# A change to a kernel

A Trainium2 kernel in Tile for eight cores. Each change is traced through the code before it is run; then its result is given, and at the end why.

## The inputs

From the reference program:

~~~python
kernel_name = 'mk_seq_postln_d1_jaxref_r8_811099'
~~~

The reference program's inputs, by name, type and shape, before any split over the cores:

~~~text
L0_attn_x: bfloat16 [8, 512, 128]
L0_attn_proj_mat: bfloat16 [8, 128]
L0_attn_Wq: bfloat16 [128, 128]
L0_attn_bq: bfloat16 [128]
L0_attn_Wk: bfloat16 [128, 128]
L0_attn_bk: bfloat16 [128]
L0_attn_Wv: bfloat16 [128, 128]
L0_attn_bv: bfloat16 [128]
L0_attn_Wo: bfloat16 [128, 128]
L0_attn_bo: bfloat16 [128]
L0_ffn_W1: bfloat16 [8, 128, 512]
L0_ffn_b1: bfloat16 [8, 512]
L0_ffn_W2: bfloat16 [8, 512, 128]
L0_ffn_b2: bfloat16 [8, 128]
L0_ffn_Wr: bfloat16 [128, 8]
L0_ffn_br: bfloat16 [8]
~~~

## The kernel

This version passes the check below.

~~~python
import contextlib
import math
import concourse.bass as bass
import concourse.tile as tile
from concourse import mybir
F32 = mybir.dt.float32
F16 = mybir.dt.float16
BF16 = mybir.dt.bfloat16
I16 = mybir.dt.int16
ALU = mybir.AluOpType
ACTF = mybir.ActivationFunctionType
ENG = mybir.EngineType
MAGIC = 12582912.0
TURN = 65536.0
P_SCALE = 4096.0
Q_SCALE = TURN / (2.0 * math.pi * math.sqrt(8.0)) / P_SCALE
EPS = 1e-5
ORDER = """
sh00:A sh01:A sq00:D ss00:A sq01:G ss01:A ps02:P wm00:P sh02:A ps03:P wm01:P sh03:A sq02:D ss02:A sq03:D ss03:A ps12:P wm02:P
sh12:A ps10:P po0:P sh10:A sq12:D wm03:P ss12:A sq10:D ss10:A oT0:D ps11:P py0:P wm12:P sh11:A bn0:D ps13:P ag0:D wm10:P ss11:A
sq11:D ad0:G pw0:G sh13:A wm11:P ps23:P ss13:A lg0:D sq13:G m80:D x10:D sh23:A mk0:D ps21:P nb0:D pT0:P wm13:P th0:A sq23:D x1T0:A
po1:P sh21:A r0:D ss23:A rB00:P sq21:D rB01:P ss21:A oT1:D ps22:P xr00:D py1:P prT0:P sh22:A ps32:P xr01:D w100:P rT0:A w102:P
ss22:A sq22:G re00:D res0:P w105:P re02:A ps20:P bn1:D w200:P re05:A ag1:D w107:P ad1:G w101:P sh20:A pw1:G re07:D w205:P re01:A
w104:P sq20:G w202:P lg1:D re04:D ss20:A w103:P w106:P sh32:A w207:P m81:D x11:D w201:P re03:A nb1:D po2:P sq32:G mk1:D re06:D
th1:A ss32:A w203:P r1:D oT2:D w206:P w204:P py2:P pT1:P b20:D rB10:P bn2:D x1T1:A rB11:P a20:D ag2:D ps30:P xr10:D d20:G ad2:G
ps31:P p20:G sh30:A prT1:P xr11:D w111:P pw2:G rT1:A w113:P ss30:A re11:D w116:P sq30:G re13:A ps33:P y0:D w112:P re16:A lg2:D
w114:P m82:D x12:D res1:P sh33:A w213:P re14:D w216:P re12:A w115:P sq33:G mk2:D pT2:P nb2:D w214:P sh31:A re15:D w117:P x1T2:A
w110:P th2:A re17:D w212:P sq31:G ss31:A w215:P w211:P re10:A r2:D rB20:P ss33:A rB21:P xr20:D w210:P w217:P po3:P xr21:D b21:D
w123:P oT3:D w126:P a21:D re23:A w124:P d21:G re26:D py3:P p21:G prT2:P re24:A w125:P bn3:D rT2:A w120:P y1:D re25:A w121:P ag3:D
re20:D res2:P ad3:G w224:P re21:A pw3:G w122:P w225:P re22:D w127:P w221:P re27:A w226:P lg3:D m83:D w223:P x13:D w220:P nb3:D
mk3:D pT3:P w222:P th3:A x1T3:D w227:P r3:D rB31:P b22:D prT3:P rB30:P a22:D xr31:D rT3:A d22:G p22:G xr30:D w136:P w134:P re36:A
y2:D w130:P re34:D res3:P re30:A w131:P w236:P re31:D w132:P w137:P re32:A w234:P re37:D w135:P w231:P re35:A w133:P w237:P re33:D
w230:P w232:P w235:P w233:P b23:D a23:D d23:G p23:G y3:D
"""
def input_shard_spec():
    return {"L0_attn_x": (("core_a", "core_b", "hbm"), None, None)}
def kernel(tc, ins, outs):
    nc = tc.nc
    out = outs[0]
    I = {k.split("_", 1)[1]: v for k, v in ins.items()}
    groups = [list(range(8))]
    es = contextlib.ExitStack()
    with es:
        cp = es.enter_context(tc.sbuf_pool(name="const", bufs=1))
        fp = es.enter_context(tc.sbuf_pool(name="feat", bufs=3))
        wp = es.enter_context(tc.sbuf_pool(name="work", bufs=2))
        hp = es.enter_context(tc.sbuf_pool(name="hid", bufs=8))
        pf = es.enter_context(tc.psum_pool(name="pf", bufs=2))
        kpools = contextlib.ExitStack()
        pk = kpools.enter_context(tc.psum_pool(name="pk", bufs=2))
        psm = kpools.enter_context(tc.psum_pool(name="pks", bufs=1))
        x_sb = cp.tile([128, 4, 128], BF16, name="x_sb")
        nc.sync.dma_start(out=x_sb[:], in_=I["attn_x"][0].rearrange("(p t) d -> p t d", t=4))
        w_sb = cp.tile([128, 4, 128], BF16, name="w_sb")
        nc.scalar.dma_start(out=w_sb[:, 0, :], in_=I["attn_Wk"][:, :])
        prep = cp.tile([64, 128], BF16, name="prep")
        nc.sync.dma_start(out=prep[:], in_=I["attn_proj_mat"][:, :].unsqueeze(0).broadcast_to([8, 8, 128]))
        nc.scalar.preload_act_table_set("silu_and_others")
        ident = cp.tile([128, 128], BF16, name="ident")
        nc.gpsimd.memset(ident[:], 1.0)
        nc.gpsimd.affine_select(out=ident[:], in_=ident[:], pattern=[[-1, 128]], compare_op=ALU.is_equal, fill=0.0, base=0, channel_multiplier=1)
        rows = cp.tile([1, 4, 128], BF16, name="rows")
        nc.gpsimd.dma_start(out=rows[:, 0, :], in_=I["attn_bk"][:].unsqueeze(0))
        mask = cp.tile([64, 8], F32, name="mask")
        nc.gpsimd.memset(mask[:], P_SCALE)
        nc.gpsimd.affine_select(out=mask[:], in_=mask[:], pattern=[[-8, 8]], compare_op=ALU.is_ge, fill=0.0, base=0, channel_multiplier=1)
        nc.gpsimd.affine_select(out=mask[:], in_=mask[:], pattern=[[8, 8]], compare_op=ALU.is_ge, fill=0.0, base=7, channel_multiplier=-1)
        nc.sync.dma_start(out=w_sb[:, 1, :], in_=I["attn_Wv"][:, :])
        for i, n in ((1, "attn_bq"), (3, "attn_bo"), (2, "attn_bv")):
            nc.sync.dma_start(out=rows[:, i, :], in_=I[n][:].unsqueeze(0))
        for i, n in ((2, "attn_Wq"), (3, "attn_Wo")):
            nc.sync.dma_start(out=w_sb[:, i, :], in_=I[n][:, :])
        w1 = cp.tile([128, 8, 512], BF16, name="w1")
        w1r = cp.tile([127, 8, 512], BF16, name="w1r")
        w2 = cp.tile([128, 8, 4, 128], BF16, name="w2")
        b2 = cp.tile([8, 128], BF16, name="b2")
        wr = cp.tile([128, 8], BF16, name="wr")
        nc.sync.dma_start(out=wr[:], in_=I["ffn_Wr"][:, :])
        brb = cp.tile([128, 8], BF16, name="brb")
        nc.sync.dma_start(out=brb[:], in_=I["ffn_br"][:].unsqueeze(0).broadcast_to([128, 8]))
        nc.sync.dma_start(out=w1[0:127], in_=I["ffn_W1"][:, 0:127, :].rearrange("e d h -> d e h"))
        nc.sync.dma_start(out=w1r[:], in_=I["ffn_W1"][:, 127, :].unsqueeze(0).broadcast_to([127, 8, 512]))
        nc.sync.dma_start(out=w1[127:128], in_=I["ffn_b1"][:, :].unsqueeze(0))
        nc.sync.dma_start(out=w2[:], in_=I["ffn_W2"][:, :, :].rearrange("e (p c) d -> p e c d", c=4))
        nc.sync.dma_start(out=b2[:], in_=I["ffn_b2"][:, :])
        kT = cp.tile([128, 2, 512], F16, name="kT")
        qT = cp.tile([128, 2, 512], F16, name="qT")
        bdp = cp.tile([128, 8, 128], BF16, name="bdp")
        ones = cp.tile([1, 128], BF16, name="ones")
        wsrc = cp.tile([128, 256], BF16, name="wsrc")
        nc.vector.memset(wsrc[:], 1.0)
        nc.vector.memset(bdp[64:128], MAGIC / 64)
        nc.vector.memset(ones[:], 1.0)
        nc.vector.memset(kT[64:128], 1.0)
        nc.gpsimd.memset(qT[64:128], 1.0)
        mhalf = cp.tile([128, 128], F16, name="mhalf")
        nc.gpsimd.memset(mhalf[:], -0.5)
        pw = cp.tile([128, 1], F32, name="pw")
        nc.gpsimd.memset(pw[:], -0.5)
        x1t = cp.tile([128, 4, 128], F16, name="x1t")
        nc.gpsimd.memset(x1t[:], 1.0)
        kvpad = cp.tile([128, 2, 4, 4, 32], F16, name="kvpad")
        nc.gpsimd.memset(kvpad[:].rearrange("p a b c d -> p (a b c d)"), 0.0)
        cen = cp.tile([128, 128], BF16, name="cen")
        nc.gpsimd.tensor_scalar(out=cen[:], in0=ident[:], scalar1=-1.0 / 128, scalar2=None, op0=ALU.add)
        xin = cp.tile([128, 136], F16, name="xin")
        nc.gpsimd.tensor_copy(out=xin[:, 0:128], in_=ident[:])
        ident16 = xin[:, 0:128]
        woT = cp.tile([128, 136], F16, name="woT")
        xb = cp.tile([128, 4, 128], F16, name="xb")
        xT = cp.tile([128, 4, 128], BF16, name="xT")
        wT = cp.tile([128, 4, 128], BF16, name="wT")
        xTf = xT[:].rearrange("p t q -> p (t q)")
        v_sb = cp.tile([128, 4, 128], F16, name="v_sb")
        sin_s = 2.0 * math.pi / TURN
        half_s = math.pi / TURN
        def sines(ps, n, s_out, u_out, sq):
            w = ps[:].bitcast(I16).rearrange("p (n two) -> p n two", two=2)[:, :, 0]
            hs = wp.tile([128, 1024], F16, name="hs", tag="hs", bufs=4)
            nc.scalar.activation(hs[:, 0:n], w, ACTF.Sin, scale=half_s)
            nc.scalar.activation(s_out, w, ACTF.Sin, scale=sin_s)
            sq.tensor_tensor(out=u_out, in0=hs[:, 0:n], in1=hs[:, 0:n], op=ALU.mult)
        def new_feat():
            return fp.tile([128, 2048], F16, name="fs", tag="fs"), fp.tile([128, 2048], F16, name="fu", tag="fu")
        def project_first(a):
            ps = pk.tile([64, 128], F32, name="pj", tag="kf")
            nc.tensor.matmul(ps[:], wT[:, 0, 64 * a : 64 * a + 64], xTf[:, 0:128], start=True, stop=False)
            nc.tensor.matmul(ps[:], rows[:, 0, 64 * a : 64 * a + 64], ones[:], start=False, stop=True)
            if a == 0:
                nc.scalar.activation(kT[0:64, a, 0:128], ps[:], ACTF.Copy, scale=Q_SCALE)
            else:
                nc.vector.tensor_scalar(out=kT[0:64, a, 0:128], in0=ps[:], scalar1=Q_SCALE, scalar2=None, op0=ALU.mult)
        def project(tgt, wi, bi, a, lo):
            ps = pf.tile([64, 512], F32, name="pj", tag="f")
            nc.tensor.matmul(ps[:, lo:512], wT[:, wi, 64 * a : 64 * a + 64], xTf[:, lo:512], start=True, stop=True)
            nc.vector.tensor_scalar(out=tgt[0:64, a, lo:512], in0=ps[:, lo:512], scalar1=Q_SCALE, scalar2=bias[:, 2 * bi + a : 2 * bi + a + 1], op0=ALU.mult, op1=ALU.add)
        with tc.manual_schedule(engines={ENG.PE, ENG.Activation, ENG.DVE}):
            hot = psm.tile([128, 256], F32, name="hot", tag="misc")
            def heat(n):
                for _ in range(n):
                    nc.tensor.matmul(hot[:], wsrc[:, 0:128], wsrc[:], start=True, stop=True)
            heat(9)
            ptt = psm.tile([128, 8, 128], BF16, name="ptt", tag="kv")
            pt, pt2 = ptt[:, 0:4, :], ptt[:, 4:8, :]
            for t in range(4):
                nc.tensor.transpose(pt[:, t, :], x_sb[:, t, :], ident[:])
            nc.tensor.transpose(pt2[:, 0, :], w_sb[:, 0, :], ident[:])
            heat(2)
            nc.vector.tensor_copy(out=xT[:, 0:1, :], in_=pt[:, 0:1, :])
            nc.scalar.copy(out=wT[:, 0, :], in_=pt2[:, 0, :])
            for j in range(8):
                if j % 3 != 2:
                    nc.vector.tensor_scalar(out=bdp[0:64, j, :], in0=prep[:], scalar1=mask[:, j : j + 1], scalar2=None, op0=ALU.mult)
                else:
                    nc.scalar.activation(bdp[0:64, j, :], prep[:], ACTF.Copy, scale=mask[:, j : j + 1])
            project_first(0)
            project_first(1)
            heat(3)
            nc.vector.tensor_copy(out=xT[:, 1:4, :], in_=pt[:, 1:4, :])
            KF = [new_feat() for _ in range(3)]
            KF.append(None)
            def kmm(ps, t, a, hh):
                nc.tensor.matmul(ps, kT[:, a, 128 * t : 128 * t + 128], bdp[:, 4 * hh : 4 * hh + 4, :], start=True, stop=True)
            def kunit(u):
                ps = pk.tile([128, 1024], F32, name="ps", tag="kf")
                for hh in range(2):
                    kmm(ps[:, 512 * hh : 512 * hh + 512], u // 2, u % 2, hh)
                return ps
            def ksines(u, ps):
                if u // 2 == 3 and u % 2 == 0:
                    KF[3] = new_feat()
                sl = slice(1024 * (u % 2), 1024 * (u % 2) + 1024)
                sines(ps, 1024, KF[u // 2][0][:, sl], KF[u // 2][1][:, sl], nc.vector)
            u0 = []
            for hh in range(2):
                ps = pf.tile([128, 512], F32, name="psf", tag="f")
                kmm(ps[:], 0, 0, hh)
                u0.append(ps)
            KP = {1: kunit(1)}
            for hh in range(2):
                sl = slice(512 * hh, 512 * hh + 512)
                sines(u0[hh], 512, KF[0][0][:, sl], KF[0][1][:, sl], nc.vector)
            pj = pk.tile([128, 1024], F32, name="pj", tag="kf")
            for i in range(2):
                for a in range(2):
                    nc.tensor.matmul(pj[0:64, 2 * i + a : 2 * i + a + 1], rows[:, i, 64 * a : 64 * a + 64], ones[:, 0:1], start=True, stop=True)
            nc.tensor.matmul(pj[:, 4:5], rows[:, 3, :], ones[:, 0:1], start=True, stop=True)
            for a in range(2):
                nc.tensor.matmul(pj[0:64, 512 * a + 128 : 512 * a + 512], wT[:, 0, 64 * a : 64 * a + 64], xTf[:, 128:512], start=True, stop=True)
            bias = cp.tile([64, 4], F32, name="bias")
            nc.vector.tensor_scalar(out=bias[:], in0=pj[0:64, 0:4], scalar1=Q_SCALE, scalar2=None, op0=ALU.mult)
            bocol = cp.tile([128, 1], F32, name="bocol")
            nc.vector.tensor_copy(out=bocol[:], in_=pj[:, 4:5])
            for a in range(2):
                nc.vector.tensor_scalar(out=kT[0:64, a, 128:512], in0=pj[0:64, 512 * a + 128 : 512 * a + 512], scalar1=Q_SCALE, scalar2=bias[:, a : a + 1], op0=ALU.mult, op1=ALU.add)
            for i in (1, 2, 3):
                nc.tensor.transpose(pt2[:, i, :], w_sb[:, i, :], ident[:])
            nc.vector.tensor_copy(out=wT[:, 1:3, :], in_=pt2[:, 1:3, :])
            nc.vector.tensor_copy(out=woT[:, 0:128], in_=pt2[:, 3, :])
            heat(4)
            KP[2] = kunit(2)
            ksines(1, KP[1])
            pv = pf.tile([128, 4, 128], F32, name="pv", tag="f")
            for t in range(4):
                nc.tensor.matmul(pv[:, t, :], xT[:, t, :], wT[:, 1, :], start=True, stop=False, skip_group_check=True)
                nc.tensor.matmul(pv[:, t, :], ones[:], rows[:, 2, :], start=False, stop=True, skip_group_check=True)
            nc.vector.tensor_copy(out=v_sb[:], in_=pv[:])
            KP[3] = kunit(3)
            ksines(2, KP[2])
            heat(4)
            KP[4] = kunit(4)
            kv = psm.tile([128, 2, 128], F32, name="kv", tag="kv")
            def kvmm(u):
                t, a = u // 2, u % 2
                if a == 0:
                    nc.tensor.matmul(kv[:, 0, :], mhalf[:], v_sb[:, t, :], start=(t == 0), stop=False, skip_group_check=True)
                for h in range(8 * a, 8 * a + 8):
                    for c, f in ((0, KF[t][1]), (1, KF[t][0])):
                        nc.tensor.matmul(kv[:, c, 8 * h : 8 * h + 8], f[:, 128 * h : 128 * h + 128], v_sb[:, t, 8 * h : 8 * h + 8],
                                         start=False, stop=(u == 7 or u == 6), skip_group_check=True)
            def router_fold():
                pw3 = pf.tile([128, 8], F32, name="pw3", tag="f")
                nc.tensor.matmul(pw3[:], cen[:], wr[:], start=True, stop=True)
                nc.vector.tensor_copy(out=xin[:, 128:136], in_=pw3[:])
            def router_fold2():
                pw4 = pf.tile([128, 8], F32, name="pw4", tag="f")
                nc.tensor.matmul(pw4[:], w_sb[:, 3, :], xin[:, 128:136], start=True, stop=True)
                nc.vector.tensor_copy(out=woT[:, 128:136], in_=pw4[:])
            def qmm(t, q):
                ps = pf.tile([128, 512], F32, name="psf", tag="f")
                for j in range(4):
                    nc.tensor.matmul(ps[:, 128 * j : 128 * j + 128], bdp[:, 4 * (q % 2) + j, :], qT[:, q // 2, 128 * t : 128 * t + 128], start=True, stop=True)
                return ps
            P = {}
            for u in range(8):
                if 2 <= u <= 6:
                    ksines(u + 1, KP[u + 1])
                if u == 6:
                    for q in range(2):
                        P[0, q] = qmm(0, q)
                heat(4 if u > 0 else 2)
                kvmm(u)
                if 1 <= u <= 3:
                    KP[u + 4] = kunit(u + 4)
                if u in (1, 2):
                    project(qT, 2, 1, u - 1, 0)
                if u == 2:
                    router_fold()
                    nc.vector.tensor_scalar(out=xb[:].rearrange("p t q -> p (t q)"), in0=xTf, scalar1=bocol[:], scalar2=None, op0=ALU.add)
                if u == 3:
                    router_fold2()
                if 3 <= u <= 6:
                    e = 2 * (u - 3)
                    nc.vector.tensor_tensor(out=w1[0:127, e : e + 2], in0=w1[0:127, e : e + 2], in1=w1r[:, e : e + 2], op=ALU.subtract)
            kvc = cp.tile([128, 128], F16, name="kvc")
            for c, sc in ((0, 4.0 / 128), (1, 1.0 / 128)):
                dst = bass.AP(tensor=kvpad[:].tensor, offset=kvpad[:, c, 0, 0, 0:8].offset, ap=[kvpad[:].ap[0], [128, 4], [40, 4], [1, 8]])
                nc.vector.tensor_scalar(out=dst, in0=kv[:, c, :].rearrange("p (g j d) -> p g j d", g=4, j=4), scalar1=sc, scalar2=None, op0=ALU.mult)
            nc.vector.tensor_scalar(out=kvc[:], in0=kv[:, 0, :], scalar1=4.0 / 128, scalar2=None, op0=ALU.mult)
        kpools.close()
        pz_pool = es.enter_context(tc.psum_pool(name="pz", bufs=3))
        patt = es.enter_context(tc.psum_pool(name="patt", bufs=2))
        pacc = es.enter_context(tc.psum_pool(name="pacc", bufs=1))
        T = {}
        OPS = {}
        def op(f):
            OPS[f.__name__] = f
            return f
        def fkey(t):
            if ("fs", t) not in T:
                T["fs", t], T["fu", t] = new_feat()
            return T["fs", t], T["fu", t]
        def phase(t, q):
            w = T["ps", t, q][:].bitcast(I16).rearrange("p (n two) -> p n two", two=2)[:, :, 0]
            return w, slice(512 * q, 512 * q + 512)
        @op
        def ps(e, t, q):
            T["ps", t, q] = qmm(t, q)
        @op
        def sh(e, t, q):
            T["hs", t, q] = wp.tile([128, 512], F16, name="hs5", tag="hs5", bufs=5)
            nc.scalar.activation(T["hs", t, q][:], phase(t, q)[0], ACTF.Sin, scale=half_s)
        @op
        def ss(e, t, q):
            w, sl = phase(t, q)
            nc.scalar.activation(fkey(t)[0][:, sl], w, ACTF.Sin, scale=sin_s)
        @op
        def sq(e, t, q):
            e.tensor_tensor(out=fkey(t)[1][:, 512 * q : 512 * q + 512], in0=T["hs", t, q][:], in1=T["hs", t, q][:], op=ALU.mult)
        @op
        def wm(e, t, q):
            pw_ = pz_pool.tile([128, 512], F32, name="warmq", tag="pz")
            nc.tensor.matmul(pw_[:], mhalf[:], fkey(t)[0][:, 512 * q : 512 * q + 512], start=True, stop=True)
        def copy(e, out, in_):
            if e is nc.scalar:
                e.copy(out=out, in_=in_)
            else:
                e.tensor_copy(out=out, in_=in_)
        @op
        def po(e, t):
            fs, fu = fkey(t)
            p = T["po", t] = patt.tile([128, 128], F32, name="po", tag="att")
            for j in range(4):
                for c, f in ((0, fu), (1, fs)):
                    for g in range(4):
                        h = 4 * g + j
                        nc.tensor.matmul(p[32 * g : 32 * g + 32, :], kvpad[:, c, g, j, :], f[:, 128 * h : 128 * h + 128],
                                         start=(j == 0 and c == 0), stop=False, skip_group_check=True)
            for g in range(4):
                nc.tensor.matmul(p[32 * g : 32 * g + 32, :], kvc[:, 32 * g : 32 * g + 32], mhalf[:], start=False, stop=True, skip_group_check=True)
        @op
        def oT(e, t):
            T["oT", t] = wp.tile([128, 128], F16, name="oT")
            copy(e, T["oT", t][:], T["po", t][:])
        @op
        def py(e, t):
            p = T["py", t] = patt.tile([128, 136], F32, name="py", tag="att")
            nc.tensor.matmul(p[:], xb[:, t, :], xin[:], start=True, stop=False)
            nc.tensor.matmul(p[:], T["oT", t][:], woT[:], start=False, stop=True)
        def bn_(t, k, src):
            T["st", t, k] = wp.tile([128, 6], F32, name="st")
            nc.vector.bn_stats(out=T["st", t, k][:], in_=src)
        def ag_(t, k):
            T["mv", t, k] = wp.tile([128, 2], F32, name="mv", bufs=4)
            nc.vector.bn_aggr(out=T["mv", t, k][:], in_=T["st", t, k][:])
        def ad_(t, k):
            T["rs", t, k] = wp.tile([128, 1], F32, name="rs", bufs=4)
            nc.gpsimd.tensor_scalar(out=T["rs", t, k][:], in0=T["mv", t, k][:, 1:2], scalar1=EPS, scalar2=None, op0=ALU.add)
        def pw_(t, k):
            nc.gpsimd.tensor_tensor(out=T["rs", t, k][:], in0=T["rs", t, k][:], in1=pw[:], op=ALU.pow)
        def norm(t, k, dst, src):
            nc.vector.tensor_scalar(out=dst, in0=src, scalar1=T["mv", t, k][:, 0:1], scalar2=T["rs", t, k][:], op0=ALU.subtract, op1=ALU.mult)
        OPS["bn"] = lambda e, t: bn_(t, 0, T["py", t][:, 0:128])
        OPS["ag"] = lambda e, t: ag_(t, 0)
        OPS["ad"] = lambda e, t: ad_(t, 0)
        OPS["pw"] = lambda e, t: pw_(t, 0)
        OPS["b2"] = lambda e, t: bn_(t, 1, T["acc", t][:])
        OPS["a2"] = lambda e, t: ag_(t, 1)
        OPS["d2"] = lambda e, t: ad_(t, 1)
        OPS["p2"] = lambda e, t: pw_(t, 1)
        @op
        def lg(e, t):
            T["lg", t] = wp.tile([128, 8], F32, name="lg")
            nc.vector.scalar_tensor_tensor(out=T["lg", t][:], in0=T["py", t][:, 128:136], scalar=T["rs", t, 0][:], in1=brb[:], op0=ALU.mult, op1=ALU.add)
        @op
        def x1(e, t):
            T["x1", t] = wp.tile([128, 128], F16, name="x1", bufs=3)
            norm(t, 0, T["x1", t][:], T["py", t][:, 0:128])
        @op
        def pT(e, t):
            T["pT", t] = patt.tile([128, 128], F16, name="pT", tag="att")
            nc.tensor.transpose(T["pT", t][:], T["x1", t][:], ident16)
        @op
        def x1T(e, t):
            copy(e, x1t[0:127, t, :], T["pT", t][0:127, :])
        @op
        def m8(e, t):
            T["m8", t] = wp.tile([128, 8], F32, name="m8")
            nc.vector.max(out=T["m8", t][:], in_=T["lg", t][:])
        @op
        def nb(e, t):
            T["nb", t] = wp.tile([128, 1], F32, name="nb")
            m = T["m8", t]
            nc.vector.tensor_scalar(out=T["nb", t][:], in0=m[:, 0:1], scalar1=m[:, 1:2], scalar2=-0.5, op0=ALU.add, op1=ALU.mult)
        @op
        def mk(e, t):
            T["mk", t] = wp.tile([128, 8], F32, name="mk")
            nc.vector.tensor_scalar(out=T["mk", t][:], in0=T["lg", t][:], scalar1=T["m8", t][:, 1:2], scalar2=0.5, op0=ALU.is_ge, op1=ALU.mult)
        @op
        def th(e, t):
            T["th", t] = wp.tile([128, 8], F32, name="th")
            nc.scalar.activation(T["th", t][:], T["lg", t][:], ACTF.Tanh, bias=T["nb", t][:])
        @op
        def r(e, t):
            T["r", t] = wp.tile([128, 8], F16, name="r")
            nc.vector.scalar_tensor_tensor(out=T["r", t][:], in0=T["th", t][:], scalar=1.0, in1=T["mk", t][:], op0=ALU.add, op1=ALU.mult)
        @op
        def rB(e, t, h):
            p = T["rB", t, h] = pz_pool.tile([128, 4, 128], F32, name="rB", tag="pz")
            for k in range(4):
                i = 4 * h + k
                nc.tensor.matmul(p[:, k, :], T["r", t][:, i : i + 1].broadcast_to([128, 128]), ident16, start=True, stop=True)
        @op
        def xr(e, t, h):
            if ("xr", t) not in T:
                T["xr", t] = wp.tile([128, 8, 128], F16, name="xr")
            nc.vector.tensor_tensor(out=T["xr", t][:, 4 * h : 4 * h + 4, :], in0=T["rB", t, h][:],
                                    in1=x1t[:, t, :].unsqueeze(1).broadcast_to([128, 4, 128]), op=ALU.mult)
        @op
        def prT(e, t):
            T["prT", t] = patt.tile([8, 128], F16, name="prT", tag="att")
            nc.tensor.transpose(T["prT", t][:], T["r", t][:], ident16)
        @op
        def rT(e, t):
            T["rT", t] = wp.tile([8, 128], F16, name="rT")
            copy(e, T["rT", t][:], T["prT", t][:])
        @op
        def res(e, t):
            T["acc", t] = pacc.tile([128, 128], F32, name="acc", tag="acc")
            T["left", t] = 8
            nc.tensor.matmul(T["acc", t][:], ident16, T["x1", t][:], start=True, stop=False, skip_group_check=True)
            nc.tensor.matmul(T["acc", t][:], T["rT", t][:], b2[:], start=False, stop=False, skip_group_check=True)
        @op
        def w1_(e, t, i):
            p = T["pz", t, i] = pz_pool.tile([128, 512], F32, name="pz", tag="pz")
            for c in range(4):
                lw = w1[:, i, :].rearrange("p (h c) -> p c h", c=4)[:, c, :]
                nc.tensor.matmul(p[:, 128 * c : 128 * c + 128], lw, T["xr", t][:, i, :], start=True, stop=True)
        @op
        def re(e, t, i):
            ht = T["ht", t, i] = hp.tile([128, 512], BF16, name="ht", tag="ht")
            if e is nc.scalar:
                e.activation(ht[:], T["pz", t, i][:], ACTF.Relu)
            else:
                e.tensor_scalar(out=ht[:], in0=T["pz", t, i][:], scalar1=0.0, scalar2=None, op0=ALU.max)
        @op
        def w2_(e, t, i):
            T["left", t] -= 1
            for c in range(4):
                nc.tensor.matmul(T["acc", t][:], T["ht", t, i][:, 128 * c : 128 * c + 128], w2[:, i, c, :], start=False,
                                 stop=(c == 3 and T["left", t] == 0), skip_group_check=True)
        OPS["w1"], OPS["w2"] = OPS["w1_"], OPS["w2_"]
        @op
        def y(e, t):
            yt = wp.tile([128, 128], BF16, name="y")
            norm(t, 1, yt[:], T["acc", t][:])
            every = T["every", t]
            inc = cc.remote_dma_broadcast_einops(every[:], yt[:], remote_sem=cc.sems[t], repeat="R p f -> S p R f")
            cc.wait_inc(cc.sems[t], inc, acquire=[every[:]])
            nc.sync.dma_start(out=out[:, :, :].rearrange("r (p t) d -> p t r d", t=4)[:, t], in_=every[:])
        T["ps", 0, 0], T["ps", 0, 1] = P[0, 0], P[0, 1]
        engine = {"P": nc.tensor, "A": nc.scalar, "D": nc.vector, "G": nc.gpsimd}
        for t in range(4):
            T["every", t] = cp.tile([128, 8, 128], BF16, name=f"every{t}")
        cc = es.enter_context(tc.collective(replica_groups=groups, shared_outs=[T["every", t][:] for t in range(4)], sems=4))
        with tc.manual_schedule(engines={ENG.PE, ENG.Activation, ENG.DVE, ENG.Pool}):
            for word in ORDER.split():
                name, e = word.split(":")
                base = next(k for k in sorted(OPS, key=len, reverse=True) if name.startswith(k) and name[len(k) :].isdigit())
                OPS[base](engine[e], *[int(c) for c in name[len(base) :]])
~~~

## The check

Each version is built for the chip and then run in the instruction-level simulator with its race detector on. The run must end, and the outputs must be finite and agree with the reference within bounds. A version can fail by a data race, a semaphore race, a deadlock, NaN or inf, wrong values, a read of memory that it has not written, or a refusal by the build. The simulator fills memory that was never written with NaN and refuses most reads of bytes that still belong to an earlier tile. Tile gives a tile its slot at its first write; tiles of one tag take their slots in the order in which the code first writes them, while other ready work may be reordered; a deadlock over slots is found when the kernel is built.

## Change 1, to the kernel above

~~~diff
--- before.py
+++ after.py
@@ -16,7 +16,7 @@
 Q_SCALE = TURN / (2.0 * math.pi * math.sqrt(8.0)) / P_SCALE
 EPS = 1e-5
 ORDER = """
-sh00:A sh01:A sq00:D ss00:A sq01:G ss01:A ps02:P wm00:P sh02:A ps03:P wm01:P sh03:A sq02:D ss02:A sq03:D ss03:A ps12:P wm02:P
+sh00:A sh01:A sq00:D ss00:A sq01:G ss01:A ps02:P km7:P kv0:D kv1:D wm00:P sh02:A ps03:P wm01:P sh03:A sq02:D ss02:A sq03:D ss03:A ps12:P wm02:P
 sh12:A ps10:P po0:P sh10:A sq12:D wm03:P ss12:A sq10:D ss10:A oT0:D ps11:P py0:P wm12:P sh11:A bn0:D ps13:P ag0:D wm10:P ss11:A
 sq11:D ad0:G pw0:G sh13:A wm11:P ps23:P ss13:A lg0:D sq13:G m80:D x10:D sh23:A mk0:D ps21:P nb0:D pT0:P wm13:P th0:A sq23:D x1T0:A
 po1:P sh21:A r0:D ss23:A rB00:P sq21:D rB01:P ss21:A oT1:D ps22:P xr00:D py1:P prT0:P sh22:A ps32:P xr01:D w100:P rT0:A w102:P
@@ -46,9 +46,9 @@
         wp = es.enter_context(tc.sbuf_pool(name="work", bufs=2))
         hp = es.enter_context(tc.sbuf_pool(name="hid", bufs=8))
         pf = es.enter_context(tc.psum_pool(name="pf", bufs=2))
+        patt = es.enter_context(tc.psum_pool(name="patt", bufs=1))
         kpools = contextlib.ExitStack()
         pk = kpools.enter_context(tc.psum_pool(name="pk", bufs=2))
-        psm = kpools.enter_context(tc.psum_pool(name="pks", bufs=1))
         x_sb = cp.tile([128, 4, 128], BF16, name="x_sb")
         nc.sync.dma_start(out=x_sb[:], in_=I["attn_x"][0].rearrange("(p t) d -> p t d", t=4))
         w_sb = cp.tile([128, 4, 128], BF16, name="w_sb")
@@ -122,41 +122,45 @@
             sq.tensor_tensor(out=u_out, in0=hs[:, 0:n], in1=hs[:, 0:n], op=ALU.mult)
         def new_feat():
             return fp.tile([128, 2048], F16, name="fs", tag="fs"), fp.tile([128, 2048], F16, name="fu", tag="fu")
-        def project_first(a):
-            ps = pk.tile([64, 128], F32, name="pj", tag="kf")
-            nc.tensor.matmul(ps[:], wT[:, 0, 64 * a : 64 * a + 64], xTf[:, 0:128], start=True, stop=False)
-            nc.tensor.matmul(ps[:], rows[:, 0, 64 * a : 64 * a + 64], ones[:], start=False, stop=True)
+        def project_first(a, ps):
+            nc.tensor.matmul(ps, wT[:, 0, 64 * a : 64 * a + 64], xTf[:, 0:128], start=True, stop=False)
+            nc.tensor.matmul(ps, rows[:, 0, 64 * a : 64 * a + 64], ones[:], start=False, stop=True)
             if a == 0:
-                nc.scalar.activation(kT[0:64, a, 0:128], ps[:], ACTF.Copy, scale=Q_SCALE)
+                nc.scalar.activation(kT[0:64, a, 0:128], ps, ACTF.Copy, scale=Q_SCALE)
             else:
-                nc.vector.tensor_scalar(out=kT[0:64, a, 0:128], in0=ps[:], scalar1=Q_SCALE, scalar2=None, op0=ALU.mult)
+                nc.vector.tensor_scalar(out=kT[0:64, a, 0:128], in0=ps, scalar1=Q_SCALE, scalar2=None, op0=ALU.mult)
         def project(tgt, wi, bi, a, lo):
             ps = pf.tile([64, 512], F32, name="pj", tag="f")
             nc.tensor.matmul(ps[:, lo:512], wT[:, wi, 64 * a : 64 * a + 64], xTf[:, lo:512], start=True, stop=True)
             nc.vector.tensor_scalar(out=tgt[0:64, a, lo:512], in0=ps[:, lo:512], scalar1=Q_SCALE, scalar2=bias[:, 2 * bi + a : 2 * bi + a + 1], op0=ALU.mult, op1=ALU.add)
         with tc.manual_schedule(engines={ENG.PE, ENG.Activation, ENG.DVE}):
-            hot = psm.tile([128, 256], F32, name="hot", tag="misc")
+            hot = patt.tile([128, 256], F32, name="hot", tag="att1")
             def heat(n):
                 for _ in range(n):
                     nc.tensor.matmul(hot[:], wsrc[:, 0:128], wsrc[:], start=True, stop=True)
             heat(9)
-            ptt = psm.tile([128, 8, 128], BF16, name="ptt", tag="kv")
-            pt, pt2 = ptt[:, 0:4, :], ptt[:, 4:8, :]
+            pt = patt.tile([128, 4, 128], BF16, name="pt", tag="att0")
+            ptw = pk.tile([128, 128], BF16, name="ptw", tag="kf")
             for t in range(4):
                 nc.tensor.transpose(pt[:, t, :], x_sb[:, t, :], ident[:])
-            nc.tensor.transpose(pt2[:, 0, :], w_sb[:, 0, :], ident[:])
+            nc.tensor.transpose(ptw[:], w_sb[:, 0, :], ident[:])
             heat(2)
             nc.vector.tensor_copy(out=xT[:, 0:1, :], in_=pt[:, 0:1, :])
-            nc.scalar.copy(out=wT[:, 0, :], in_=pt2[:, 0, :])
+            nc.scalar.copy(out=wT[:, 0, :], in_=ptw[:])
             for j in range(8):
                 if j % 3 != 2:
                     nc.vector.tensor_scalar(out=bdp[0:64, j, :], in0=prep[:], scalar1=mask[:, j : j + 1], scalar2=None, op0=ALU.mult)
                 else:
                     nc.scalar.activation(bdp[0:64, j, :], prep[:], ACTF.Copy, scale=mask[:, j : j + 1])
-            project_first(0)
-            project_first(1)
+            pj0 = pk.tile([64, 2, 512], F32, name="pj0", tag="kf")
+            project_first(0, pj0[:, 0, 0:128])
+            project_first(1, pj0[:, 1, 0:128])
+            for a in range(2):
+                nc.tensor.matmul(pj0[:, 1, 256 + a : 257 + a], rows[:, 0, 64 * a : 64 * a + 64], ones[:, 0:1], start=True, stop=True)
             heat(3)
             nc.vector.tensor_copy(out=xT[:, 1:4, :], in_=pt[:, 1:4, :])
+            bias = cp.tile([64, 4], F32, name="bias")
+            nc.vector.tensor_scalar(out=bias[:, 0:2], in0=pj0[:, 1, 256:258], scalar1=Q_SCALE, scalar2=None, op0=ALU.mult)
             KF = [new_feat() for _ in range(3)]
             KF.append(None)
             def kmm(ps, t, a, hh):
@@ -180,36 +184,35 @@
             for hh in range(2):
                 sl = slice(512 * hh, 512 * hh + 512)
                 sines(u0[hh], 512, KF[0][0][:, sl], KF[0][1][:, sl], nc.vector)
-            pj = pk.tile([128, 1024], F32, name="pj", tag="kf")
-            for i in range(2):
-                for a in range(2):
-                    nc.tensor.matmul(pj[0:64, 2 * i + a : 2 * i + a + 1], rows[:, i, 64 * a : 64 * a + 64], ones[:, 0:1], start=True, stop=True)
-            nc.tensor.matmul(pj[:, 4:5], rows[:, 3, :], ones[:, 0:1], start=True, stop=True)
+            pj = pk.tile([64, 2, 512], F32, name="pj", tag="kf")
             for a in range(2):
-                nc.tensor.matmul(pj[0:64, 512 * a + 128 : 512 * a + 512], wT[:, 0, 64 * a : 64 * a + 64], xTf[:, 128:512], start=True, stop=True)
-            bias = cp.tile([64, 4], F32, name="bias")
-            nc.vector.tensor_scalar(out=bias[:], in0=pj[0:64, 0:4], scalar1=Q_SCALE, scalar2=None, op0=ALU.mult)
+                nc.tensor.matmul(pj[:, a, 128:512], wT[:, 0, 64 * a : 64 * a + 64], xTf[:, 128:512], start=True, stop=True)
+                nc.vector.tensor_scalar(out=kT[0:64, a, 128:512], in0=pj[:, a, 128:512], scalar1=Q_SCALE, scalar2=bias[:, a : a + 1], op0=ALU.mult, op1=ALU.add)
+            pt2 = patt.tile([128, 3, 128], BF16, name="pt2", tag="att0")
+            for i in (1, 2, 3):
+                nc.tensor.transpose(pt2[:, i - 1, :], w_sb[:, i, :], ident[:])
+            heat(2)
+            KP[2] = kunit(2)
+            nc.vector.tensor_copy(out=wT[:, 1:3, :], in_=pt2[:, 0:2, :])
+            nc.vector.tensor_copy(out=woT[:, 0:128], in_=pt2[:, 2, :])
+            ksines(1, KP[1])
+            pb = pf.tile([128, 8], F32, name="pb", tag="f")
+            for a in range(2):
+                nc.tensor.matmul(pb[0:64, a : a + 1], rows[:, 1, 64 * a : 64 * a + 64], ones[:, 0:1], start=True, stop=True)
+            nc.tensor.matmul(pb[:, 2:3], rows[:, 3, :], ones[:, 0:1], start=True, stop=True)
             bocol = cp.tile([128, 1], F32, name="bocol")
-            nc.vector.tensor_copy(out=bocol[:], in_=pj[:, 4:5])
-            for a in range(2):
-                nc.vector.tensor_scalar(out=kT[0:64, a, 128:512], in0=pj[0:64, 512 * a + 128 : 512 * a + 512], scalar1=Q_SCALE, scalar2=bias[:, a : a + 1], op0=ALU.mult, op1=ALU.add)
-            for i in (1, 2, 3):
-                nc.tensor.transpose(pt2[:, i, :], w_sb[:, i, :], ident[:])
-            nc.vector.tensor_copy(out=wT[:, 1:3, :], in_=pt2[:, 1:3, :])
-            nc.vector.tensor_copy(out=woT[:, 0:128], in_=pt2[:, 3, :])
-            heat(4)
-            KP[2] = kunit(2)
-            ksines(1, KP[1])
             pv = pf.tile([128, 4, 128], F32, name="pv", tag="f")
             for t in range(4):
                 nc.tensor.matmul(pv[:, t, :], xT[:, t, :], wT[:, 1, :], start=True, stop=False, skip_group_check=True)
                 nc.tensor.matmul(pv[:, t, :], ones[:], rows[:, 2, :], start=False, stop=True, skip_group_check=True)
+            nc.vector.tensor_scalar(out=bias[:, 2:4], in0=pb[0:64, 0:2], scalar1=Q_SCALE, scalar2=None, op0=ALU.mult)
+            nc.vector.tensor_copy(out=bocol[:], in_=pb[:, 2:3])
             nc.vector.tensor_copy(out=v_sb[:], in_=pv[:])
             KP[3] = kunit(3)
             ksines(2, KP[2])
             heat(4)
             KP[4] = kunit(4)
-            kv = psm.tile([128, 2, 128], F32, name="kv", tag="kv")
+            kv = patt.tile([128, 2, 128], F32, name="kv", tag="att0")
             def kvmm(u):
                 t, a = u // 2, u % 2
                 if a == 0:
@@ -238,6 +241,8 @@
                 if u == 6:
                     for q in range(2):
                         P[0, q] = qmm(0, q)
+                if u == 7:
+                    break
                 heat(4 if u > 0 else 2)
                 kvmm(u)
                 if 1 <= u <= 3:
@@ -252,15 +257,11 @@
                 if 3 <= u <= 6:
                     e = 2 * (u - 3)
                     nc.vector.tensor_tensor(out=w1[0:127, e : e + 2], in0=w1[0:127, e : e + 2], in1=w1r[:, e : e + 2], op=ALU.subtract)
-            kvc = cp.tile([128, 128], F16, name="kvc")
-            for c, sc in ((0, 4.0 / 128), (1, 1.0 / 128)):
-                dst = bass.AP(tensor=kvpad[:].tensor, offset=kvpad[:, c, 0, 0, 0:8].offset, ap=[kvpad[:].ap[0], [128, 4], [40, 4], [1, 8]])
-                nc.vector.tensor_scalar(out=dst, in0=kv[:, c, :].rearrange("p (g j d) -> p g j d", g=4, j=4), scalar1=sc, scalar2=None, op0=ALU.mult)
-            nc.vector.tensor_scalar(out=kvc[:], in0=kv[:, 0, :], scalar1=4.0 / 128, scalar2=None, op0=ALU.mult)
         kpools.close()
         pz_pool = es.enter_context(tc.psum_pool(name="pz", bufs=3))
-        patt = es.enter_context(tc.psum_pool(name="patt", bufs=2))
         pacc = es.enter_context(tc.psum_pool(name="pacc", bufs=1))
+        kvc = cp.tile([128, 128], F16, name="kvc")
+        slots, held = [1, 0], {}
         T = {}
         OPS = {}
         def op(f):
@@ -273,6 +274,22 @@
         def phase(t, q):
             w = T["ps", t, q][:].bitcast(I16).rearrange("p (n two) -> p n two", two=2)[:, :, 0]
             return w, slice(512 * q, 512 * q + 512)
+        def attps(shape, dt, name):
+            k = slots.pop(0)
+            held[name] = k
+            return patt.tile(shape, dt, name=name, tag=f"att{k}")
+        def done(name):
+            slots.append(held.pop(name))
+        @op
+        def km(e, u):
+            kvmm(u)
+        @op
+        def kv_(e, c):
+            dst = bass.AP(tensor=kvpad[:].tensor, offset=kvpad[:, c, 0, 0, 0:8].offset, ap=[kvpad[:].ap[0], [128, 4], [40, 4], [1, 8]])
+            nc.vector.tensor_scalar(out=dst, in0=kv[:, c, :].rearrange("p (g j d) -> p g j d", g=4, j=4), scalar1=(1.0 if c else 4.0) / 128, scalar2=None, op0=ALU.mult)
+            if c == 0:
+                nc.vector.tensor_scalar(out=kvc[:], in0=kv[:, 0, :], scalar1=4.0 / 128, scalar2=None, op0=ALU.mult)
+        OPS["kv"] = kv_
         @op
         def ps(e, t, q):
             T["ps", t, q] = qmm(t, q)
@@ -299,7 +316,7 @@
         @op
         def po(e, t):
             fs, fu = fkey(t)
-            p = T["po", t] = patt.tile([128, 128], F32, name="po", tag="att")
+            p = T["po", t] = attps([128, 128], F32, "po%d" % t)
             for j in range(4):
                 for c, f in ((0, fu), (1, fs)):
                     for g in range(4):
@@ -312,9 +329,10 @@
         def oT(e, t):
             T["oT", t] = wp.tile([128, 128], F16, name="oT")
             copy(e, T["oT", t][:], T["po", t][:])
+            done("po%d" % t)
         @op
         def py(e, t):
-            p = T["py", t] = patt.tile([128, 136], F32, name="py", tag="att")
+            p = T["py", t] = attps([128, 136], F32, "py%d" % t)
             nc.tensor.matmul(p[:], xb[:, t, :], xin[:], start=True, stop=False)
             nc.tensor.matmul(p[:], T["oT", t][:], woT[:], start=False, stop=True)
         def bn_(t, k, src):
@@ -346,13 +364,15 @@
         def x1(e, t):
             T["x1", t] = wp.tile([128, 128], F16, name="x1", bufs=3)
             norm(t, 0, T["x1", t][:], T["py", t][:, 0:128])
+            done("py%d" % t)
         @op
         def pT(e, t):
-            T["pT", t] = patt.tile([128, 128], F16, name="pT", tag="att")
+            T["pT", t] = attps([128, 128], F16, "pT%d" % t)
             nc.tensor.transpose(T["pT", t][:], T["x1", t][:], ident16)
         @op
         def x1T(e, t):
             copy(e, x1t[0:127, t, :], T["pT", t][0:127, :])
+            done("pT%d" % t)
         @op
         def m8(e, t):
             T["m8", t] = wp.tile([128, 8], F32, name="m8")
@@ -388,12 +408,13 @@
                                     in1=x1t[:, t, :].unsqueeze(1).broadcast_to([128, 4, 128]), op=ALU.mult)
         @op
         def prT(e, t):
-            T["prT", t] = patt.tile([8, 128], F16, name="prT", tag="att")
+            T["prT", t] = attps([8, 128], F16, "prT%d" % t)
             nc.tensor.transpose(T["prT", t][:], T["r", t][:], ident16)
         @op
         def rT(e, t):
             T["rT", t] = wp.tile([8, 128], F16, name="rT")
             copy(e, T["rT", t][:], T["prT", t][:])
+            done("prT%d" % t)
         @op
         def res(e, t):
             T["acc", t] = pacc.tile([128, 128], F32, name="acc", tag="acc")
~~~

### Trace

1. Hunks in order.
 - ORDER: `km7:P kv0:D kv1:D` inserted after `ps02:P`.
 - Pools: `patt` moves ahead of `pk` with bufs=1 and tags att0/att1; `psm` goes.
 - `project_first` takes a PSUM slice. `hot` goes to att1, `pt` to att0, `ptw` to kf; new `pj0` in kf; `bias[:, 0:2]` written early.
 - `pj` becomes [64, 2, 512]; `pt2` goes to att0; new `pb` in tag f; `bias[:, 2:4]` and `bocol` come from it; `kv` to att0.
 - Loop breaks at u == 7; the `kvpad`/`kvc` writes leave the first block for op `kv_`, and the last `kvmm` for op `km`.
 - `attps`/`done` choose the tag for po, py, pT, prT.

2. PSUM space. First phase: pf 2 banks, patt att0 + att1 = 2, pk two slots of 4 KiB = 4; eight in all. After `kpools.close()`: pf 2, patt 2, pz 3, pacc 1; eight again. `patt` sits below `pk` and stays open, so `kv` may outlive the close. The sum fits exactly.

3. Tag kf in write order: ptw, pj0, KP1, pj, KP2, KP3... KP1 needs ptw released; its only reader is `nc.scalar.copy(out=wT[:, 0, :], in_=ptw[:])`, traced earlier. pj needs pj0 released; its readers are the Copy on ACT, the `tensor_scalar` for a = 1 and the `bias[:, 0:2]` write, all earlier. Does KP2 deadlock, since `KP[2] = kunit(2)` stands before `ksines(1, KP[1])`? KP1's PSUM readers are two ACT Sin instructions. ACT reaches them after the u0 sines and needs no PE work past `kunit(2)`; their `hs` tile is the third of four buffers. DVE ahead of the u = 1 square waits only on `pj` and `pt2`, whose PE writes precede `kunit(2)`. No cycle forms.

4. pj0 in banks. It is [64, 2, 512] F32: index a is one 2 KiB bank. `project_first(0, ...)` fills bank 0, read by ACT; `project_first(1, ...)` fills bank 1 columns 0:128, read by DVE. Then columns 256 and 257 of bank 1 get `start=True` matmuls. The Trainium skill's PSUM page says such a start clears written-bits over the bank but not data, and the 0:128 group had already closed with `stop=True`. Column 257's start clears the bit of 256, whose value stays, and nothing accumulates on it. DVE's read of 0:128 against PE's write in the same bank is ordered by the tracked bank dependency, so neither values nor a collision go wrong here.

5. bias by index. Old: column 2i+a from rows i. New: columns 0,1 from `rows[:, 0, ...]` in pj0, columns 2,3 from `rows[:, 1, ...]` in `pb[0:64, 0:2]`. kT uses `bias[:, a : a + 1]`, after the first write. `project(qT, 2, 1, u - 1, 0)` reads columns 2 and 3 at u = 1 and 2, after the second write. `bocol` comes from `pb[:, 2:3]`, rows 3 = bo, and is first read at u == 2. Every column has a writer in time.

6. pj and the new loop. For a = 0 PE writes bank 0 columns 128:512, DVE reads it; for a = 1 PE writes bank 1. Overlap of DVE on bank 0 with PE on bank 1 is on different banks. kT columns 128:512 are written before `kunit(2)` (t = 1, columns 128:256) in the trace.

7. att0: pt, pt2, kv. pt's readers are the copies to `xT[:, 0:1]` and `xT[:, 1:4]`, both traced before pt2's first transpose. pt2 is [128, 3, 128] with index i-1: Wv at 0, Wq at 1, Wo at 2. The copies `wT[:, 1:3] <- pt2[:, 0:2]` and `woT <- pt2[:, 2]` match. `pv` reads `wT[:, 1]` after that copy. kv's first write is in kvmm(0), later still. pt2's transposes wait for DVE, which at that point waits on nothing later on PE.

8. Tag f: u0[0], u0[1], pb, pv, then project/router tiles. pb waits for u0[0], read only by ACT sines already traced. At u = 1 the next `project` tile needs pb free; its two DVE readers stand before `v_sb`'s copy. Closed. pb itself gets three start matmuls on disjoint columns; data survive each clear.

9. Loop end. At u = 5, ksines(6) makes KF[3]; at u = 6, ksines(7) reads KP[7], qmm fills P[0,0] and P[0,1], kvmm(6) runs. At u = 7, `break`: only heat and kvmm(7) were left for that trip, as projections stop at 2 and `w1` updates at 6. Nothing else is lost.

10. Does the kv accumulation survive the pause? Between kvmm(6) and km7 PE writes only pf (ps02); kv's bank att0 gets no other start. The first `start=(t == 0)` cleared the bank's bits and half 1 was filled by overwrite, so km7 (h = 8..15, t = 3) adds correctly.

11. Word parsing. `km7` matches "km" with "7"; `kv0` cannot match "kv_" and matches "kv" with "0". `kv_(e, 0)` scales by 4/128 and also writes kvc; c = 1 scales by 1/128. All equal the removed code. kvpad and kvc are first read in po0, after kv0 and kv1.

12. Feature slots, three per tag. KF[3] takes KF[0]'s; fkey(0), made at sq00, takes one of KF[1], KF[2], read only by kvmm(2..5) in block one. fkey(1) takes the other. fkey(2), first written around ss23/sq23, needs KF[3], whose last reader km7 stands far earlier. No wait looks forward.

13. Attention slots by hand, `slots = [1, 0]`. po0 takes 1 (hot's last heat is at u = 6); oT0 leaves [0, 1]. py0 takes 0 (kv, last read by kv1, earlier); x10 leaves [1, 0]. pT0 takes 1; x1T0 leaves [0, 1]. po1 takes 0; oT1 leaves [1, 0]; py1 takes 1; prT0 takes 0, list empty; rT0 leaves [0]; x11 leaves [0, 1]. po2 takes 0; oT2 gives [1, 0]; py2 takes 1; pT1 takes 0, empty; x1T1 gives [0]; prT1 takes 0; rT1 gives [0]; x12 gives [0, 1]. pT2 takes 0; x1T2 gives [1, 0]; po3 takes 1; oT3 gives [0, 1]; py3 takes 0; prT2 takes 1; rT2 gives [1]; x13 gives [1, 0]; pT3 takes 1; x1T3 gives [0, 1]; prT3 takes 0. `pop` never meets an empty list.

14. Is `done` in x1 too early, given that lg also reads py? lg0, lg1, lg2 and lg3 each stand before their x1 in ORDER, as do the bn ops. So every new tile's predecessor has all its readers earlier in the trace, and no slot wait can point forward.

15. Operands: DVE and ACT read bf16 or F32 PSUM, write SBUF; Pool gets nothing from PSUM. SBUF gains nothing: bias, bocol and kvc only move.

16. Weighing: the riskiest access is `km7` writing kv after the pools change; `patt` being opened before `kpools` closes it, and py0 taking att0 only after kv1 settles the reuse. No fault was found; the forecast is a pass, with leftover doubt over the builder's treatment of slots across the two schedule blocks.

Verdict before the run: it passes the check (chance of passing: 88 in 100).

### Result

The version passed the check.

## Why change 1 passed

A near version deadlocked:

~~~text
concourse.bass_interp.DeadlockException: Deadlock detected!
Tile prT_983 (needed by I-984, InstMatmult from kernel.py::405) is waiting for a slot of tag 'att0' of pool 'patt' (bufs=1); all of that tag's slots are held by py_940.
If the tiles on a line above must be live at the same time, raise bufs= for their tag or give some of them another tag.
Core 0, ins I-987, InstMatmult from kernel.py::421 deadlocked waiting for instruction I-984, InstMatmult from kernel.py::405 to start in instruction I-987
Core 0, ins I-988, InstMatmult from kernel.py::421 deadlocked waiting for instruction I-987, InstMatmult from kernel.py::421 to start in instruction I-988
[cut]
~~~

From that version to this one:

~~~diff
--- before.py
+++ after.py
@@ -262,4 +262,5 @@
         pacc = es.enter_context(tc.psum_pool(name="pacc", bufs=1))
         kvc = cp.tile([128, 128], F16, name="kvc")
+        slots, held = [1, 0], {}
         T = {}
         OPS = {}
@@ -275,6 +276,9 @@
             return w, slice(512 * q, 512 * q + 512)
         def attps(shape, dt, name):
-            T["natt"] = T.get("natt", 0) + 1
-            return patt.tile(shape, dt, name=name, tag=f"att{(T['natt']) % 2}")
+            k = slots.pop(0)
+            held[name] = k
+            return patt.tile(shape, dt, name=name, tag=f"att{k}")
+        def done(name):
+            slots.append(held.pop(name))
         @op
         def km(e, u):
@@ -313,5 +317,5 @@
         def po(e, t):
             fs, fu = fkey(t)
-            p = T["po", t] = attps([128, 128], F32, "po")
+            p = T["po", t] = attps([128, 128], F32, "po%d" % t)
             for j in range(4):
                 for c, f in ((0, fu), (1, fs)):
@@ -326,7 +330,8 @@
             T["oT", t] = wp.tile([128, 128], F16, name="oT")
             copy(e, T["oT", t][:], T["po", t][:])
+            done("po%d" % t)
         @op
         def py(e, t):
-            p = T["py", t] = attps([128, 136], F32, "py")
+            p = T["py", t] = attps([128, 136], F32, "py%d" % t)
             nc.tensor.matmul(p[:], xb[:, t, :], xin[:], start=True, stop=False)
             nc.tensor.matmul(p[:], T["oT", t][:], woT[:], start=False, stop=True)
@@ -360,11 +365,13 @@
             T["x1", t] = wp.tile([128, 128], F16, name="x1", bufs=3)
             norm(t, 0, T["x1", t][:], T["py", t][:, 0:128])
+            done("py%d" % t)
         @op
         def pT(e, t):
-            T["pT", t] = attps([128, 128], F16, "pT")
+            T["pT", t] = attps([128, 128], F16, "pT%d" % t)
             nc.tensor.transpose(T["pT", t][:], T["x1", t][:], ident16)
         @op
         def x1T(e, t):
             copy(e, x1t[0:127, t, :], T["pT", t][0:127, :])
+            done("pT%d" % t)
         @op
         def m8(e, t):
@@ -402,5 +409,5 @@
         @op
         def prT(e, t):
-            T["prT", t] = attps([8, 128], F16, "prT")
+            T["prT", t] = attps([8, 128], F16, "prT%d" % t)
             nc.tensor.transpose(T["prT", t][:], T["r", t][:], ident16)
         @op
@@ -408,4 +415,5 @@
             T["rT", t] = wp.tile([8, 128], F16, name="rT")
             copy(e, T["rT", t][:], T["prT", t][:])
+            done("prT%d" % t)
         @op
         def res(e, t):
~~~

The easiest place to break was the choice of attention bank. `patt` now has bufs=1 and two tags, so a new tile is safe in a tag whose last reader stands earlier in ORDER. `k = slots.pop(0)` takes only a tag of the initial `[1, 0]`, left by `hot` and `kv`, or one that `slots.append(held.pop(name))` has returned, and each `done` follows the tile's last reader in the code: oT for po, x1T for pT, rT for prT, and x1 for py, with bn and lg placed before x1.

At `prT1` the list holds only 0: py2 has att1, and pT1 returned att0 at `x1T1`. So prT1 takes att0, free.

The near version alternated by `(T['natt']) % 2`. py2 was the eighth tile and got att0; pT1, ninth, att1; prT1, tenth, att0 again. py2's last reader, `x12:D`, stands after `re11:D`, which needs `w111:P`, and that stands after `prT1:P` on PE. PE waits for py2's slot, and DVE waits for PE. The message names `att0`, held by `py_940`, needed by `prT_983`; it prints no t, but by this count prT1 is the only prT whose tag was last given to a py, and that py is py2. The one-slot rule comes from the message, the order from the code. The deadlock was found when the kernel was built, so no simulator run followed.

On a chip. No chip run of this version is shown, and a pass in the simulator leaves that open.

The trace in hindsight. The forecast was right. Step 13 decided it, with step 14 for the readers: recounting the pops and returns gives the same tags throughout, never a pop from an empty list, and prT1 on att0 while py2 holds att1. Step 3 is false in "waits only on `pj` and `pt2`": DVE ahead of the u = 1 square also holds the two u0 squares, which wait for ACT's half-angle sines; those need no later PE work, so its conclusion stands. The pass settles step 16's doubt about slots across the two schedule blocks for this build and simulator run. Step 15's "bf16 or F32" is false as a list: pT and prT are float16, and the sines read PSUM as int16. Both engines may read any dtype from PSUM, so its conclusion stands. No step rested on left-out lines.

To carry over. When rotating tiles are given fixed one-slot tags, walk the issue order and check that each tile's tag was last held by a tile whose final reader stands earlier; strict alternation fails when one tile, here py2, still has a reader to come as the second tile after it is written, and that reader waits for PE work behind that write, as `x12` does through `re11` and `w111`.
